# A change to a kernel

A Trainium2 kernel in Tile for eight cores. Each change is traced through the code before it is run; then its result is given, and at the end why.

## The inputs

From the reference program:

~~~python
kernel_name = 'mk_conv_seq_d2_conv_nchw512_r2_0c22c0'
~~~

The reference program's inputs, by name, type and shape, before any split over the cores:

~~~text
x: bfloat16 [4, 256, 32, 32]
L0_conv_Wb: bfloat16 [256, 256]
L0_conv_Wc: bfloat16 [256, 256]
L0_conv_Wd: bfloat16 [256, 256]
L0_conv_gamma: bfloat16 [1]
L1_conv_gamma: bfloat16 [256]
L1_conv_beta: bfloat16 [256]
L1_conv_wq: bfloat16 [256, 256]
L1_conv_bq: bfloat16 [256]
L1_conv_wk: bfloat16 [256, 256]
L1_conv_bk: bfloat16 [256]
L1_conv_wv: bfloat16 [256, 256]
L1_conv_bv: bfloat16 [256]
L1_conv_wp: bfloat16 [256, 256]
L1_conv_bp: bfloat16 [256]
~~~

## The kernel

This version passes the check below.

~~~python
import contextlib
from concourse import bass, mybir
from concourse.libnrt import (
    PhysicalAddress,
    get_dma_mask_from_physical,
    logical_to_physical_core_id,
)
BF = mybir.dt.bfloat16
F32 = mybir.dt.float32
I32 = mybir.dt.int32
ACT = mybir.ActivationFunctionType
ALU = mybir.AluOpType
AX = mybir.AxisListType
ET = mybir.EngineType
P = 128
GROUPS = [list(range(8))]
CHUNKS = [(0, 256), (256, 128), (384, 128)]
NORM2_MAX = 480.0
RECIP_MIN, RECIP_MAX = 1e-30, 1e24
def input_shard_spec():
    return {"x": (("core_a", "core_b"), None, None, None)}
def _phys(arm, rank):
    lg = arm.logical - arm.logical % 8 + rank
    return logical_to_physical_core_id(lg, arm.node_id_4)
def _route(arm, rank):
    ph = _phys(arm, rank)
    pa = PhysicalAddress.from_phys(ph, node_id=arm.node_id_4)
    mask = get_dma_mask_from_physical(arm.pa.phys, pa.phys)
    return dict(pid=pa.pnc, routing_id=pa.rid, dma_engine_mask=mask)
def _incs(arm, ranks):
    return sum(
        bin(get_dma_mask_from_physical(_phys(arm, r), arm.pa.phys)).count("1")
        for r in ranks
    )
def kernel(tc, ins, outs):
    nc = tc.nc
    x, out = ins["x"], outs[0]
    pe, act, dve, pool = nc.tensor, nc.scalar, nc.vector, nc.gpsimd
    Exp = ACT.Exp
    xv = x[0].rearrange("(t p) h w -> p t (h w)", p=P)
    ov = out[:, :, :, :].rearrange("b (t p) h w -> b p t (h w)", p=P)
    with contextlib.ExitStack() as es:
        cst = es.enter_context(tc.tile_pool(name="cst", bufs=1))
        big = es.enter_context(tc.tile_pool(name="big", bufs=1))
        wk = es.enter_context(tc.tile_pool(name="wk", bufs=2))
        sm = es.enter_context(tc.tile_pool(name="sm", bufs=4))
        psb = es.enter_context(
            tc.tile_pool(name="psb", bufs=2, space=bass.MemoryType.PSUM)
        )
        psm = es.enter_context(
            tc.tile_pool(name="psm", bufs=4, space=bass.MemoryType.PSUM)
        )
        def mm(*a, **k):
            k.setdefault("skip_group_check", True)
            return pe.matmul(*a, **k)
        st_p = cst.tile([P, 4], F32, name="st_p")
        kp = big.tile([P, 2, 512], BF, name="kp")
        vp = big.tile([P, 4, 4, 65], BF, name="vp")
        fl8 = cst.tile([1, 8, 1], F32, name="fl8")
        gats = [
            [big.tile([P, 2, 2, 2, w], BF, name="gat%d%d" % (c, sd)) for sd in range(2)]
            for c, (n0, w) in enumerate(CHUNKS)
        ]
        fx1p = big.tile([P, 2, 512], BF, name="fx1p")
        fgat = big.tile([P, 8, 1024], BF, name="fgat")
        def wload(name, eng):
            t = big.tile([P, 2, 256], BF, name="n_" + name)
            eng.dma_start(
                out=t[:], in_=ins[name][:, :].rearrange("(t p) c -> p t c", p=P)
            )
            return t
        wb = wload("L0_conv_Wb", act)
        wc = wload("L0_conv_Wc", act)
        xs = big.tile([P, 2, 1024], BF, name="xs")
        act.dma_start(out=xs[:, :, 0:512], in_=xv[:, :, 0:512])
        act.preload_act_table_set("natural_log_exp_and_others")
        half = nc.sync.partition_id() % 2
        xq = big.tile([P, 2, 512], BF, name="xq")
        def qload(c):
            n0, w = CHUNKS[c]
            at = nc.sync.snap(half * w + 2 * n0)
            nc.sync.dma_start(out=xq[:, :, n0 : n0 + w], in_=xv[:, :, bass.ds(at, w)])
        qload(0)
        wd = wload("L0_conv_Wd", nc.sync)
        nc.sync.dma_start(out=xs[:, :, 512:1024], in_=xv[:, :, 512:1024])
        for c in range(1, len(CHUNKS)):
            qload(c)
        wq = wload("L1_conv_wq", nc.sync)
        wkk = wload("L1_conv_wk", nc.sync)
        wv = wload("L1_conv_wv", nc.sync)
        wp = wload("L1_conv_wp", nc.sync)
        with contextlib.ExitStack() as es2:
            cc = es2.enter_context(
                tc.collective(
                    replica_groups=GROUPS,
                    shared_outs=[st_p[:], kp[:], vp[:], fl8[:], fx1p[:], fgat[:]]
                    + [g[:] for gg in gats for g in gg],
                    sems=8 + 2 * len(CHUNKS),
                )
            )
            es2.enter_context(
                tc.manual_schedule(engines={ET.PE, ET.Activation, ET.DVE, ET.Pool})
            )
            s_st, s_k0, s_k1, s_v0, s_v1, s_fl, s_f0, s_f1 = cc.sems[:8]
            s_g = cc.sems[8:]
            wz = cst.tile([P, 512], BF, name="wz")
            dve.memset(wz[:], 0.0)
            avg = cst.tile([P, P], F32, name="avg")
            dve.memset(avg[:], 1.0 / P)
            ident = cst.tile([P, P], BF, name="ident")
            pool.memset(ident[:], 1.0)
            pool.affine_select(
                out=ident[:], in_=ident[:], compare_op=ALU.is_equal, fill=0.0, base=0,
                pattern=[[-1, P]], channel_multiplier=1,
            )
            g0b = cst.tile([P, 1], BF, name="g0b")
            pool.dma_start(
                out=g0b[:], in_=ins["L0_conv_gamma"][:].partition_broadcast(P)
            )
            dT = big.tile([P, 8, 257], BF, name="dT")
            pool.memset(dT[:, :, 256:257], 1.0)
            grp = cst.tile([P, 16, 8], F32, name="grp")
            pool.memset(grp[:], 1.0 / 8192)
            pool.affine_select(
                out=grp[:], in_=grp[:], compare_op=ALU.is_ge, fill=0.0, base=0,
                pattern=[[-8, 16], [0, 8]], channel_multiplier=1,
            )
            pool.affine_select(
                out=grp[:], in_=grp[:], compare_op=ALU.is_ge, fill=0.0, base=7,
                pattern=[[8, 16], [0, 8]], channel_multiplier=-1,
            )
            vrow = cst.tile([12, P], BF, name="vrow")
            for i, n in enumerate(["gamma", "beta", "bq", "bk", "bv", "bp"]):
                pool.dma_start(
                    out=vrow[2 * i : 2 * i + 2, :],
                    in_=ins["L1_conv_" + n][:].rearrange("(t p) -> t p", p=P),
                )
            ind = cst.tile([P, 2, 1], BF, name="ind")
            pool.memset(ind[:], 0.0)
            pool.memset(ind[0:64, 0:1, :], 1.0)
            pool.memset(ind[64:128, 1:2, :], 1.0)
            eps = cst.tile([P, 1], F32, name="eps")
            pool.memset(eps[:], 1e-5)
            ones = cst.tile([P, 1], F32, name="ones")
            pool.memset(ones[:], 1.0)
            v = big.tile([P, 4, 4, 65], BF, name="v")
            pool.memset(v[:, :, :, 64:65], 1.0)
            def spin(n):
                wps = psm.tile([P, 512], F32, name="wps", tag="m")
                for i in range(n):
                    mm(wps[:], wz[:, 0:P], wz[:], start=True, stop=True)
            spin(6)
            def copy(eng, o, i):
                (act.copy if eng is act else dve.tensor_copy)(out=o, in_=i)
            def wtrans(w, name, eng):
                ps = psm.tile([P, 2, 256], BF, name="ps_wt", tag="m")
                for ot in range(2):
                    for ct in range(2):
                        pe.transpose(
                            ps[:, ct, ot * P : (ot + 1) * P],
                            w[:, ot, ct * P : (ct + 1) * P],
                            ident[:],
                        )
                t = big.tile([P, 2, 256], BF, name="t_" + name)
                if eng is None:
                    return t, ps
                copy(eng, t[:], ps[:])
                return t
            a_sb = big.tile([P, 2, 256], BF, name="a_sb")
            for ct in range(2):
                aps = psm.tile([P, 256], F32, name="aps", tag="m")
                for ot in range(2):
                    mm(
                        aps[:], wb[:, ot, ct * P : (ct + 1) * P], wc[:, ot, :],
                        start=(ot == 0), stop=(ot == 1),
                    )
                copy((dve, act)[ct], a_sb[:, ct, :], aps[:])
            z = big.tile([P, 2, 512], BF, name="z")
            def Z(hf, ea, eb):
                n = slice(256 * hf, 256 * hf + 256)
                for mt in range(2):
                    zp = psm.tile([P, 256], F32, name="zp", tag="m")
                    for ct in range(2):
                        mm(
                            zp[:], a_sb[:, ct, mt * P : (mt + 1) * P], xq[:, ct, n],
                            start=(ct == 0), stop=(ct == 1),
                        )
                    copy((ea, eb)[mt], z[:, mt, n], zp[:])
            g0 = cst.tile([P, 1], F32, name="g0")
            dps = psm.tile([P, 2, 256], BF, name="dps", tag="m")
            wdT = big.tile([P, 2, 256], BF, name="wdT")
            def WDT():
                for ot in range(2):
                    for ct in range(2):
                        pe.transpose(
                            dps[:, ct, ot * P : (ot + 1) * P],
                            wd[:, ot, ct * P : (ct + 1) * P], ident[:],
                        )
                dve.tensor_copy(out=g0[:], in_=g0b[:])
                dve.tensor_scalar(
                    out=wdT[:], in0=dps[:], scalar1=g0[:], scalar2=None, op0=ALU.mult
                )
            def DT(jp, eng):
                dp = psm.tile([P, 2, 256], F32, name="dp", tag="m")
                for jj in range(2):
                    j = 2 * jp + jj
                    for ct in range(2):
                        mm(
                            dp[:, jj, :], xs[:, ct, j * P : (j + 1) * P], wdT[:, ct, :],
                            start=(ct == 0), stop=(ct == 1),
                        )
                copy(eng, dT[:, 2 * jp : 2 * jp + 2, 0:256], dp[:])
            x1 = big.tile([P, 2, 512], BF, name="x1")
            junk = big.tile([P, 2, P], BF, name="junk")
            sta = cst.tile([P, 4, 4], F32, name="sta")
            shift = cst.tile([P, 1], F32, name="shift")
            rs4 = cst.tile([P, 4], F32, name="rs4")
            ex, accL, ats, xas = {}, {}, {}, {}
            def SHIFT():
                sp = psm.tile([P, P], F32, name="sh", tag="m")
                for ct in range(2):
                    mm(sp[:], xs[:, ct, 0:P], z[:, ct, 0:P], start=(ct == 0), stop=(ct == 1))
                nmx = cst.tile([P, 1], F32, name="nmx0")
                dve.reduce_max(out=nmx[:], in_=sp[:], axis=AX.X, negate=True)
                return nmx
            def SHIFT2(nmx):
                sp = psm.tile([P, 1], F32, name="sh2", tag="m")
                mm(sp[:], avg[:], nmx[:], start=True, stop=True)
                dve.tensor_copy(out=shift[:], in_=sp[:])
            def L0S(s, mid=None):
                hf, m0 = s // 2, 4 * (s % 2)
                sp = psb.tile([P, 4, 256], F32, name="sp", tag="b")
                for jj in range(4):
                    j = m0 + jj
                    for ct in range(2):
                        mm(
                            sp[:, jj, :], xs[:, ct, j * P : (j + 1) * P],
                            z[:, ct, 256 * hf : 256 * hf + 256],
                            start=(ct == 0), stop=(ct == 1),
                        )
                    if mid and jj == 1:
                        mid()
                e = ex[s] = wk.tile([P, 4, 256], BF, name="ex")
                act.activation(out=e[:], in_=sp[:], func=Exp, bias=shift[:])
            def L0PV(s):
                hf, m0 = s // 2, 4 * (s % 2)
                for ii in range(2):
                    i = 2 * hf + ii
                    if m0 == 0:
                        accL[i] = psm.tile([P, 257], F32, name="accL", tag="m")
                    for jj in range(4):
                        mm(
                            accL[i][:], ex[s][:, jj, ii * P : (ii + 1) * P],
                            dT[:, m0 + jj, :], start=(m0 + jj == 0), stop=(m0 + jj == 7),
                        )
            def L0N(i, eng):
                dve.reciprocal(out=rs4[:, i : i + 1], in_=accL[i][:, 256:257])
                at = ats[i] = wk.tile([P, 256], BF, name="at")
                if eng is act:
                    act.activation(
                        out=at[:], in_=accL[i][:, 0:256], func=ACT.Copy,
                        scale=rs4[:, i : i + 1],
                    )
                else:
                    dve.tensor_scalar(
                        out=at[:], in0=accL[i][:, 0:256], scalar1=rs4[:, i : i + 1],
                        scalar2=None, op0=ALU.mult,
                    )
            def L0X(i, pl, tag):
                n = slice(i * P, (i + 1) * P)
                xas[i] = []
                for ct in range(2):
                    xa = pl.tile([P, P], F32, name="xa", tag=tag)
                    mm(xa[:], ident[:], xq[:, ct, n], start=True, stop=False)
                    xas[i].append(xa)
            def L0A(i):
                n = slice(i * P, (i + 1) * P)
                xa = xas[i]
                for ct in range(2):
                    mm(
                        xa[ct][:], ats[i][:, ct * P : (ct + 1) * P], ident[:],
                        start=False, stop=True,
                    )
                for ct in range(2):
                    dve.tensor_scalar(
                        out=x1[:, ct, n], in0=xa[ct][:], scalar1=1.0, scalar2=0.0,
                        op0=ALU.mult, op1=ALU.add, accum_out=sta[:, ct, i : i + 1],
                    )
                    act.activation(
                        out=junk[:, 1 - ct, :], in_=xa[1 - ct][:], func=ACT.Square,
                        accum_out=sta[:, 3 - ct, i : i + 1],
                    )
            Z(0, dve, act)
            WDT()
            nmx = SHIFT()
            L0S(0, lambda: SHIFT2(nmx))
            DT(0, dve)
            Z(1, act, act)
            L0S(1)
            DT(1, dve)
            DT(2, dve)
            DT(3, dve)
            L0PV(0)
            L0S(2)
            L0PV(1)
            L0N(0, dve)
            L0N(1, dve)
            L0S(3)
            L0X(0, psm, "m")
            L0A(0)
            L0X(1, psm, "m")
            L0A(1)
            L0PV(2)
            wqT = wtrans(wq, "wq", dve)
            L0PV(3)
            L0N(2, act)
            L0N(3, dve)
            spin(2)
            L0X(2, psb, "b")
            L0X(3, psm, "m")
            L0A(2)
            L0A(3)
            st_o = cst.tile([P, 4], F32, name="st_o")
            dve.tensor_reduce(out=st_o[:], in_=sta[:], axis=AX.X, op=ALU.add)
            def send_peer(dst, src, sem):
                for arm in tc.SwitchCoreId([ET.Pool], n=256):
                    cc.remote_dma(
                        dst, src, remote_sem=sem, **_route(arm, (arm.logical % 8) ^ 1)
                    )
            send_peer(st_p[:], st_o[:], s_st)
            vps = psm.tile([P, 12], BF, name="vps", tag="m")
            pe.transpose(vps[:], vrow[:], ident[:12, :12])
            vec = cst.tile([P, 6, 2], F32, name="vec")
            dve.tensor_copy(out=vec[:].rearrange("p a b -> p (a b)"), in_=vps[:])
            vecb = cst.tile([P, 6, 2], BF, name="vecb")
            dve.tensor_copy(out=vecb[:].rearrange("p a b -> p (a b)"), in_=vps[:])
            GA, BE, BQ, BK, BV, BP = range(6)
            wkT = wtrans(wkk, "wk", act)
            wvT = wtrans(wv, "wv", act)
            xg = big.tile([P, 2, 512], BF, name="xg")
            for ct in range(2):
                dve.tensor_scalar(
                    out=xg[:, ct, :], in0=x1[:, ct, :], scalar1=vec[:, GA, ct : ct + 1],
                    scalar2=None, op0=ALU.mult,
                )
            gps = psm.tile([P, 4], F32, name="gps", tag="m")
            grp2 = grp[:].rearrange("p a b -> p (a b)")
            mm(gps[:], grp2, st_o[:], start=True, stop=False)
            spin(2)
            cc.wait_inc(s_st, 16, acquire=[st_p[:]])
            mm(gps[:], grp2, st_p[:], start=False, stop=True)
            nvar = cst.tile([P, 2], F32, name="nvar")
            gmean = cst.tile([P, 2], F32, name="gmean")
            dve.tensor_copy(out=gmean[:], in_=gps[:, 0:2])
            for ct in range(2):
                dve.scalar_tensor_tensor(
                    out=nvar[:, ct : ct + 1], in0=gmean[:, ct : ct + 1],
                    scalar=gmean[:, ct : ct + 1], in1=gps[:, 2 + ct : 3 + ct],
                    op0=ALU.mult, op1=ALU.subtract,
                )
            mg = cst.tile([P, 2], F32, name="mg")
            dve.tensor_tensor(out=mg[:], in0=gmean[:], in1=vec[:, GA, :], op=ALU.mult)
            lnv = cst.tile([P, 2], F32, name="lnv")
            act.activation(out=lnv[:], in_=nvar[:], func=ACT.Ln, bias=eps[:], scale=-1.0)
            rstd = cst.tile([P, 2], F32, name="rstd")
            act.activation(out=rstd[:], in_=lnv[:], func=Exp, scale=-0.5)
            bps = psm.tile([P, 4, 2], F32, name="bps", tag="m")
            bias = cst.tile([P, 4, 2], F32, name="bias")
            for s, w in ((0, wqT), (1, wkT), (2, wvT)):
                for ot in range(2):
                    for ct in range(2):
                        mm(
                            bps[:, s, ot : ot + 1], w[:, ct, ot * P : (ot + 1) * P],
                            vecb[:, BE, ct : ct + 1],
                            start=(s == 0 and ot == 0 and ct == 0), stop=True,
                        )
            dve.tensor_tensor(
                out=bias[:, 0:3, :], in0=bps[:, 0:3, :], in1=vec[:, BQ : BV + 1, :], op=ALU.add
            )
            bvb = cst.tile([P, 2], BF, name="bvb")
            dve.tensor_copy(out=bvb[:], in_=bias[:, 2, :])
            spin(4)
            hn = big.tile([P, 2, 512], BF, name="hn")
            for hf in range(2):
                n = slice(256 * hf, 256 * hf + 256)
                for ct in range(2):
                    dve.tensor_scalar(
                        out=hn[:, ct, n], in0=xg[:, ct, n], scalar1=mg[:, ct : ct + 1],
                        scalar2=rstd[:, ct : ct + 1], op0=ALU.subtract, op1=ALU.mult,
                    )
            q = big.tile([P, 2, 512], BF, name="q")
            k = big.tile([P, 2, 512], BF, name="k")
            def proj(dst, w, b, hp, eng, lo=0, hi=512):
                pq = psm.tile([P, 512], F32, name="pq", tag="m")
                for ct in range(2):
                    mm(
                        pq[:, lo:hi], w[:, ct, hp * P : (hp + 1) * P], hn[:, ct, lo:hi],
                        start=(ct == 0), stop=(ct == 1),
                    )
                bb = bias[:, b, hp : hp + 1]
                if eng is act:
                    act.activation(
                        out=dst[:, hp, lo:hi], in_=pq[:, lo:hi], func=ACT.Identity, bias=bb
                    )
                else:
                    dve.tensor_scalar(
                        out=dst[:, hp, lo:hi], in0=pq[:, lo:hi], scalar1=bb, scalar2=None,
                        op0=ALU.add,
                    )
            def vproj(jp):
                pv = psm.tile([P, 2, 256], F32, name="pv", tag="m")
                for jj in range(2):
                    j = 2 * jp + jj
                    for ct in range(2):
                        mm(
                            pv[:, jj, :], hn[:, ct, j * P : (j + 1) * P], wvT[:, ct, :],
                            start=(ct == 0), stop=(ct == 1),
                        )
                dve.tensor_copy(
                    out=v[:, 2 * jp : 2 * jp + 2, :, 0:64],
                    in_=pv[:].rearrange("p a (h d) -> p a h d", h=4),
                )
            NC = len(CHUNKS)
            steps = []
            for c, (n0, w) in enumerate(CHUNKS):
                order = [(0, 0), (1, 0), (0, 1), (1, 1)]
                if c == NC - 1:
                    order = [(0, 0), (0, 1), (1, 0), (1, 1)]
                for hp, side in order:
                    nj = 512 // w
                    for j0 in range(0, 4, nj):
                        steps.append((c, hp, side, j0, nj))
            ids = [(c, hp if c == NC - 1 else 0) for c, hp, _, _, _ in steps]
            pts = {}
            def S(t):
                c, hp, side, j0, nj = steps[t]
                n0, w = CHUNKS[c]
                sp = psb.tile([P, 2, nj, w], F32, name="sp2", tag="b")
                ks = (k, kp)[side]
                for jj in range(nj):
                    j = j0 + jj
                    for h in range(2):
                        mm(
                            sp[:, h, jj, :],
                            ks[64 * h : 64 * h + 64, hp, j * P : (j + 1) * P],
                            q[64 * h : 64 * h + 64, hp, n0 : n0 + w],
                            start=True, stop=True,
                        )
                pt = pts[t] = wk.tile([P, 2, nj, w], BF, name="pt", tag="pt", bufs=4)
                act.activation(out=pt[:], in_=sp[:], func=Exp, scale=0.125)
            accs = {}
            def PV(t):
                c, hp, side, j0, nj = steps[t]
                n0, w = CHUNKS[c]
                g = ids[t][1]
                first = ids.index(ids[t]) == t
                last = t + 1 == len(steps) or ids[t + 1] != ids[t]
                split = c == NC - 1
                if first:
                    for i in range(w // P):
                        accs[c, g, i] = psm.tile(
                            [P, 2 if split else 4, 65], F32, name="acc", tag="m"
                        )
                vs = (v, vp)[side]
                for i in range(w // P):
                    for jj in range(nj):
                        for h in range(2):
                            mm(
                                accs[c, g, i][:, h if split else 2 * hp + h, :],
                                pts[t][:, h, jj, i * P : (i + 1) * P],
                                vs[:, j0 + jj, 2 * hp + h, :],
                                start=(first and jj == 0 and h == 0),
                                stop=(last and jj == nj - 1 and h == 1),
                            )
            at2s, ans = {}, {}
            def NORM(c, g, i):
                acc = accs[c, g, i]
                nh = 2 if c == NC - 1 else 4
                rc = sm.tile([P, nh, 1], F32, name="rc%d" % nh)
                dve.reciprocal(out=rc[:], in_=acc[:, :, 64:65])
                an = ans[c, g, i] = wk.tile([P, nh, 64], BF, name="an%d" % nh)
                dve.tensor_tensor(
                    out=an[:], in0=acc[:, :, 0:64],
                    in1=rc[:].to_broadcast([P, nh, 64]), op=ALU.mult,
                )
            def TR(c, g, i):
                an = ans[c, g, i][:].rearrange("p h d -> p (h d)")
                nt_ = 1 if c == NC - 1 else 2
                tp2 = psm.tile([P, nt_, P], BF, name="tp2", tag="m")
                for ct in range(nt_):
                    pe.transpose(tp2[:, ct, :], an[:, ct * P : (ct + 1) * P], ident[:])
                if (c, g) not in at2s:
                    at2s[c, g] = wk.tile([P, nt_, CHUNKS[c][1]], BF, name="at2_%d" % nt_)
                dve.tensor_copy(out=at2s[c, g][:, :, i * P : (i + 1) * P], in_=tp2[:])
            def rsc(c):
                return gats[c][0][:, 0, :, 0, :]
            def PROJ(c):
                n0, w = CHUNKS[c]
                pr = psm.tile([P, 2, w], F32, name="pr", tag="m")
                for ot in range(2):
                    for ct in range(2):
                        mm(
                            pr[:, ot, :], wpT[:, ct, ot * P : (ot + 1) * P],
                            at2s[c, 0][:, ct, :], start=(ct == 0), stop=(ct == 1),
                        )
                for ot in range(2):
                    dve.scalar_tensor_tensor(
                        out=rsc(c)[:, ot, :], in0=pr[:, ot, :], scalar=bias[:, 3, ot : ot + 1],
                        in1=x1[:, ot, n0 : n0 + w], op0=ALU.add, op1=ALU.add,
                    )
            prl = {}
            def PROJL(part):
                c = NC - 1
                n0, w = CHUNKS[c]
                if part == 0:
                    prl[0] = psb.tile([P, 2, 512], F32, name="prl", tag="b")
                    for ot in range(2):
                        mm(
                            prl[0][:, ot, 0:w], ident[:], x1[:, ot, n0 : n0 + w],
                            start=True, stop=False,
                        )
                for ot in range(2):
                    mm(
                        prl[0][:, ot, 0:w], wpT[:, part, ot * P : (ot + 1) * P],
                        at2s[c, part][:, 0, :], start=False, stop=(part == 1),
                    )
                if part == 1:
                    act.activation(
                        out=rsc(c)[:, 0, :], in_=prl[0][:, 0, 0:w], func=ACT.Identity,
                        bias=bias[:, 3, 0:1],
                    )
                    dve.tensor_scalar(
                        out=rsc(c)[:, 1, :], in0=prl[0][:, 1, 0:w], scalar1=bias[:, 3, 1:2],
                        scalar2=None, op0=ALU.add,
                    )
            def SEND(c, sa, sb):
                n0, w = CHUNKS[c]
                lastc = c == NC - 1
                engs = [ET.Pool, ET.SP] + ([ET.Activation] if lastc else [])
                for arm in tc.SwitchCoreId(engs, n=256):
                    rank = arm.logical % 8
                    if rank:
                        for t in range(2):
                            cc.remote_dma(
                                gats[c][rank // 4][:, rank // 2 % 2, t, rank % 2, :],
                                rsc(c)[:, t, :],
                                remote_sem=(sa, sb)[rank // 4], **_route(arm, 0),
                            )
                    else:
                        for sd, sem in ((0, sa), (1, sb)):
                            g = gats[c][sd]
                            eng = act if (lastc and sd == 0) else nc.sync
                            cc.wait_inc(
                                sem, 2 * _incs(arm, range(4 * sd + 1 - sd, 4 * sd + 4)),
                                acquire=[g[:]] if sd else [g[:, 0, :, 1, :], g[:, 1]],
                            )
                            for b in range(2):
                                eng.dma_start(
                                    out=ov[2 * sd + b][:, :, 2 * n0 : 2 * (n0 + w)],
                                    in_=g[:, b].rearrange("p t g n -> p t (g n)"),
                                )
            def check_scores():
                nps = psm.tile([P, 16, 2], F32, name="nps", tag="m")
                for a in range(2):
                    for hp in range(2):
                        for i in range(4):
                            mm(
                                nps[:, 8 * a + 4 * hp + i, :],
                                sq[:, a, hp, i * P : (i + 1) * P],
                                ind[:].rearrange("p a b -> p (a b)"),
                                start=(a == 0 and hp == 0 and i == 0), stop=True,
                            )
                okt = cst.tile([P, 32], F32, name="okt")
                cnt = cst.tile([P, 2], F32, name="cnt")
                dve.tensor_scalar(
                    out=okt[:], in0=nps[:].rearrange("p a b -> p (a b)"),
                    scalar1=NORM2_MAX, scalar2=0.0, op0=ALU.is_le, op1=ALU.add,
                    accum_out=cnt[:, 0:1],
                )
                cl = cst.tile([P, 4], F32, name="cl")
                dve.tensor_scalar(
                    out=cl[:], in0=rs4[:], scalar1=RECIP_MIN, scalar2=RECIP_MAX,
                    op0=ALU.max, op1=ALU.min,
                )
                ok4 = cst.tile([P, 4], F32, name="ok4")
                dve.scalar_tensor_tensor(
                    out=ok4[:], in0=cl[:], scalar=1.0, in1=rs4[:],
                    op0=ALU.mult, op1=ALU.is_equal, accum_out=cnt[:, 1:2],
                )
                return cnt
            proj(q, wqT, 0, 0, dve, 0, 256)
            proj(k, wkT, 1, 0, act, 0, 256)
            proj(k, wkT, 1, 0, dve, 256, 512)
            send_peer(kp[:, 0, :], k[:, 0, :], s_k0)
            S(0)
            proj(q, wqT, 0, 1, dve, 0, 256)
            S(1)
            proj(k, wkT, 1, 1, dve)
            send_peer(kp[:, 1, :], k[:, 1, :], s_k1)
            vproj(0)
            S(2)
            vproj(1)
            wpT = wtrans(wp, "wp", dve)
            send_peer(
                vp[:].rearrange("p a h d -> p (a h d)"),
                v[:].rearrange("p a h d -> p (a h d)"), s_v0,
            )
            S(3)
            PV(0)
            for ot in range(2):
                for ct in range(2):
                    mm(
                        bps[:, 3, ot : ot + 1], wpT[:, ct, ot * P : (ot + 1) * P],
                        bvb[:, ct : ct + 1], start=(ot == 0 and ct == 0), stop=True,
                    )
            dve.tensor_tensor(
                out=bias[:, 3, :], in0=bps[:, 3, :], in1=vec[:, BP, :], op=ALU.add
            )
            cc.wait_inc(s_k0, 16, acquire=[kp[:, 0, :]])
            cc.wait_inc(s_k1, 16, acquire=[kp[:, 1, :]])
            cc.wait_inc(s_v0, 16, acquire=[vp[:]])
            PV(1)
            nt = len(steps)
            todo = []
            for t in range(2, nt):
                if t + 2 < nt:
                    S(t + 2)
                PV(t)
                if t == 2:
                    proj(q, wqT, 0, 0, dve, 256, 512)
                    proj(q, wqT, 0, 1, dve, 256, 512)
                if t == 3:
                    sq = big.tile([P, 2, 2, 512], BF, name="sq")
                    for a, s in ((0, q), (1, k)):
                        dve.tensor_tensor(out=sq[:, a], in0=s[:], in1=s[:], op=ALU.mult)
                if todo:
                    todo.pop(0)()
                if t == 5:
                    cnt = check_scores()
                if t == 6:
                    cps = psm.tile([1, 1], F32, name="cps", tag="m")
                    mm(cps[:], cnt[:, 0:1], ones[:], start=True, stop=False)
                    mm(cps[:], cnt[:, 1:2], ones[:], start=False, stop=True)
                    fl = cst.tile([1, 1], F32, name="fl")
                    dve.tensor_copy(out=fl[:], in_=cps[:])
                    cc.remote_dma_broadcast_einops(
                        fl8[:], fl[:], remote_sem=s_fl, repeat="R p f -> S p R f"
                    )
                c, g = ids[t]
                if t + 1 == nt or ids[t + 1] != ids[t]:
                    n_i = CHUNKS[c][1] // P
                    for i in range(n_i):
                        NORM(c, g, i)
                    todo.append(lambda c=c, g=g, n_i=n_i: [TR(c, g, i) for i in range(n_i)])
                    if c < NC - 1:
                        def fin(c=c):
                            PROJ(c)
                            SEND(c, s_g[2 * c], s_g[2 * c + 1])
                        todo.append(fin)
            while len(todo) > 1:
                todo.pop(0)()
            PROJL(0)
            todo.pop(0)()
            PROJL(1)
            SEND(NC - 1, s_g[2 * NC - 2], s_g[2 * NC - 1])
            cc.wait_inc(s_fl, 16, acquire=[fl8[:]])
            tot = cst.tile([1, 1], F32, name="tot")
            dve.tensor_reduce(
                out=tot[:], in_=fl8[:].rearrange("p a b -> p (a b)"), axis=AX.X, op=ALU.add
            )
            bad = cst.tile([1, 1], I32, name="bad")
            dve.tensor_scalar(
                out=bad[:], in0=tot[:], scalar1=float(8 * P * 36), scalar2=None,
                op0=ALU.not_equal,
            )
~~~

## The check

Each version is built for the chip and then run in the instruction-level simulator with its race detector on. The run must end, and the outputs must be finite and agree with the reference within bounds. A version can fail by a data race, a semaphore race, a deadlock, NaN or inf, wrong values, a read of memory that it has not written, or a refusal by the build. The simulator fills memory that was never written with NaN and refuses most reads of bytes that still belong to an earlier tile. Tile gives a tile its slot at its first write; tiles of one tag take their slots in the order in which the code first writes them, while other ready work may be reordered; a deadlock over slots is found when the kernel is built.

## Change 1, to the kernel above

~~~diff
--- before.py
+++ after.py
@@ -54,6 +54,7 @@
             k.setdefault("skip_group_check", True)
             return pe.matmul(*a, **k)
         st_p = cst.tile([P, 4], F32, name="st_p")
+        dTp = big.tile([P, 4, 257], BF, name="dTp")
         kp = big.tile([P, 2, 512], BF, name="kp")
         vp = big.tile([P, 4, 4, 65], BF, name="vp")
         fl8 = cst.tile([1, 8, 1], F32, name="fl8")
@@ -71,20 +72,20 @@
             return t
         wb = wload("L0_conv_Wb", act)
         wc = wload("L0_conv_Wc", act)
-        xs = big.tile([P, 2, 1024], BF, name="xs")
-        act.dma_start(out=xs[:, :, 0:512], in_=xv[:, :, 0:512])
         act.preload_act_table_set("natural_log_exp_and_others")
         half = nc.sync.partition_id() % 2
         xq = big.tile([P, 2, 512], BF, name="xq")
-        def qload(c):
+        xp = big.tile([P, 2, 512], BF, name="xp")
+        def xload(t, c, peer):
             n0, w = CHUNKS[c]
-            at = nc.sync.snap(half * w + 2 * n0)
-            nc.sync.dma_start(out=xq[:, :, n0 : n0 + w], in_=xv[:, :, bass.ds(at, w)])
-        qload(0)
+            at = nc.sync.snap(2 * n0 + w - half * w if peer else half * w + 2 * n0)
+            nc.sync.dma_start(out=t[:, :, n0 : n0 + w], in_=xv[:, :, bass.ds(at, w)])
+        xload(xq, 0, False)
         wd = wload("L0_conv_Wd", nc.sync)
-        nc.sync.dma_start(out=xs[:, :, 512:1024], in_=xv[:, :, 512:1024])
         for c in range(1, len(CHUNKS)):
-            qload(c)
+            xload(xq, c, False)
+        for c in range(len(CHUNKS)):
+            xload(xp, c, True)
         wq = wload("L1_conv_wq", nc.sync)
         wkk = wload("L1_conv_wk", nc.sync)
         wv = wload("L1_conv_wv", nc.sync)
@@ -93,16 +94,16 @@
             cc = es2.enter_context(
                 tc.collective(
                     replica_groups=GROUPS,
-                    shared_outs=[st_p[:], kp[:], vp[:], fl8[:], fx1p[:], fgat[:]]
+                    shared_outs=[st_p[:], dTp[:], kp[:], vp[:], fl8[:], fx1p[:], fgat[:]]
                     + [g[:] for gg in gats for g in gg],
-                    sems=8 + 2 * len(CHUNKS),
+                    sems=9 + 2 * len(CHUNKS),
                 )
             )
             es2.enter_context(
                 tc.manual_schedule(engines={ET.PE, ET.Activation, ET.DVE, ET.Pool})
             )
-            s_st, s_k0, s_k1, s_v0, s_v1, s_fl, s_f0, s_f1 = cc.sems[:8]
-            s_g = cc.sems[8:]
+            s_st, s_k0, s_k1, s_v0, s_v1, s_fl, s_f0, s_f1, s_dT = cc.sems[:9]
+            s_g = cc.sems[9:]
             wz = cst.tile([P, 512], BF, name="wz")
             dve.memset(wz[:], 0.0)
             avg = cst.tile([P, P], F32, name="avg")
@@ -117,7 +118,7 @@
             pool.dma_start(
                 out=g0b[:], in_=ins["L0_conv_gamma"][:].partition_broadcast(P)
             )
-            dT = big.tile([P, 8, 257], BF, name="dT")
+            dT = big.tile([P, 4, 257], BF, name="dT")
             pool.memset(dT[:, :, 256:257], 1.0)
             grp = cst.tile([P, 16, 8], F32, name="grp")
             pool.memset(grp[:], 1.0 / 8192)
@@ -150,6 +151,11 @@
                 for i in range(n):
                     mm(wps[:], wz[:, 0:P], wz[:], start=True, stop=True)
             spin(6)
+            def send_peer(dst, src, sem):
+                for arm in tc.SwitchCoreId([ET.Pool], n=256):
+                    cc.remote_dma(
+                        dst, src, remote_sem=sem, **_route(arm, (arm.logical % 8) ^ 1)
+                    )
             def copy(eng, o, i):
                 (act.copy if eng is act else dve.tensor_copy)(out=o, in_=i)
             def wtrans(w, name, eng):
@@ -196,6 +202,7 @@
                             dps[:, ct, ot * P : (ot + 1) * P],
                             wd[:, ot, ct * P : (ct + 1) * P], ident[:],
                         )
+            def WDT2():
                 dve.tensor_copy(out=g0[:], in_=g0b[:])
                 dve.tensor_scalar(
                     out=wdT[:], in0=dps[:], scalar1=g0[:], scalar2=None, op0=ALU.mult
@@ -206,7 +213,7 @@
                     j = 2 * jp + jj
                     for ct in range(2):
                         mm(
-                            dp[:, jj, :], xs[:, ct, j * P : (j + 1) * P], wdT[:, ct, :],
+                            dp[:, jj, :], xq[:, ct, j * P : (j + 1) * P], wdT[:, ct, :],
                             start=(ct == 0), stop=(ct == 1),
                         )
                 copy(eng, dT[:, 2 * jp : 2 * jp + 2, 0:256], dp[:])
@@ -219,7 +226,7 @@
             def SHIFT():
                 sp = psm.tile([P, P], F32, name="sh", tag="m")
                 for ct in range(2):
-                    mm(sp[:], xs[:, ct, 0:P], z[:, ct, 0:P], start=(ct == 0), stop=(ct == 1))
+                    mm(sp[:], xq[:, ct, 0:P], z[:, ct, 0:P], start=(ct == 0), stop=(ct == 1))
                 nmx = cst.tile([P, 1], F32, name="nmx0")
                 dve.reduce_max(out=nmx[:], in_=sp[:], axis=AX.X, negate=True)
                 return nmx
@@ -227,23 +234,21 @@
                 sp = psm.tile([P, 1], F32, name="sh2", tag="m")
                 mm(sp[:], avg[:], nmx[:], start=True, stop=True)
                 dve.tensor_copy(out=shift[:], in_=sp[:])
-            def L0S(s, mid=None):
-                hf, m0 = s // 2, 4 * (s % 2)
+            def L0S(s):
+                hf, xk = s // 2, (xq, xp)[s % 2]
                 sp = psb.tile([P, 4, 256], F32, name="sp", tag="b")
-                for jj in range(4):
-                    j = m0 + jj
-                    for ct in range(2):
-                        mm(
-                            sp[:, jj, :], xs[:, ct, j * P : (j + 1) * P],
+                for j in range(4):
+                    for ct in range(2):
+                        mm(
+                            sp[:, j, :], xk[:, ct, j * P : (j + 1) * P],
                             z[:, ct, 256 * hf : 256 * hf + 256],
                             start=(ct == 0), stop=(ct == 1),
                         )
-                    if mid and jj == 1:
-                        mid()
                 e = ex[s] = wk.tile([P, 4, 256], BF, name="ex")
                 act.activation(out=e[:], in_=sp[:], func=Exp, bias=shift[:])
             def L0PV(s):
                 hf, m0 = s // 2, 4 * (s % 2)
+                d = (dT, dTp)[s % 2]
                 for ii in range(2):
                     i = 2 * hf + ii
                     if m0 == 0:
@@ -251,7 +256,7 @@
                     for jj in range(4):
                         mm(
                             accL[i][:], ex[s][:, jj, ii * P : (ii + 1) * P],
-                            dT[:, m0 + jj, :], start=(m0 + jj == 0), stop=(m0 + jj == 7),
+                            d[:, jj, :], start=(m0 + jj == 0), stop=(m0 + jj == 7),
                         )
             def L0N(i, eng):
                 dve.reciprocal(out=rs4[:, i : i + 1], in_=accL[i][:, 256:257])
@@ -293,13 +298,17 @@
             Z(0, dve, act)
             WDT()
             nmx = SHIFT()
-            L0S(0, lambda: SHIFT2(nmx))
+            L0S(0)
+            WDT2()
+            SHIFT2(nmx)
             DT(0, dve)
+            DT(1, dve)
             Z(1, act, act)
+            send_peer(
+                dTp[:].rearrange("p a b -> p (a b)"), dT[:].rearrange("p a b -> p (a b)"), s_dT
+            )
+            cc.wait_inc(s_dT, 16, acquire=[dTp[:]])
             L0S(1)
-            DT(1, dve)
-            DT(2, dve)
-            DT(3, dve)
             L0PV(0)
             L0S(2)
             L0PV(1)
@@ -308,25 +317,20 @@
             L0S(3)
             L0X(0, psm, "m")
             L0A(0)
+            L0PV(2)
             L0X(1, psm, "m")
             L0A(1)
-            L0PV(2)
-            wqT = wtrans(wq, "wq", dve)
+            L0X(2, psb, "b")
             L0PV(3)
             L0N(2, act)
-            L0N(3, dve)
-            spin(2)
-            L0X(2, psb, "b")
+            L0N(3, act)
+            wqT = wtrans(wq, "wq", dve)
+            spin(1)
+            L0A(2)
             L0X(3, psm, "m")
-            L0A(2)
             L0A(3)
             st_o = cst.tile([P, 4], F32, name="st_o")
             dve.tensor_reduce(out=st_o[:], in_=sta[:], axis=AX.X, op=ALU.add)
-            def send_peer(dst, src, sem):
-                for arm in tc.SwitchCoreId([ET.Pool], n=256):
-                    cc.remote_dma(
-                        dst, src, remote_sem=sem, **_route(arm, (arm.logical % 8) ^ 1)
-                    )
             send_peer(st_p[:], st_o[:], s_st)
             vps = psm.tile([P, 12], BF, name="vps", tag="m")
             pe.transpose(vps[:], vrow[:], ident[:12, :12])
@@ -446,7 +450,7 @@
                             q[64 * h : 64 * h + 64, hp, n0 : n0 + w],
                             start=True, stop=True,
                         )
-                pt = pts[t] = wk.tile([P, 2, nj, w], BF, name="pt", tag="pt", bufs=4)
+                pt = pts[t] = wk.tile([P, 2, nj, w], BF, name="pt", tag="pt", bufs=7)
                 act.activation(out=pt[:], in_=sp[:], func=Exp, scale=0.125)
             accs = {}
             def PV(t):
@@ -549,7 +553,7 @@
                     else:
                         for sd, sem in ((0, sa), (1, sb)):
                             g = gats[c][sd]
-                            eng = act if (lastc and sd == 0) else nc.sync
+                            eng = pool if c == 1 else act if (lastc and sd == 0) else nc.sync
                             cc.wait_inc(
                                 sem, 2 * _incs(arm, range(4 * sd + 1 - sd, 4 * sd + 4)),
                                 acquire=[g[:]] if sd else [g[:, 0, :, 1, :], g[:, 1]],
@@ -588,81 +592,98 @@
                     op0=ALU.mult, op1=ALU.is_equal, accum_out=cnt[:, 1:2],
                 )
                 return cnt
-            proj(q, wqT, 0, 0, dve, 0, 256)
-            proj(k, wkT, 1, 0, act, 0, 256)
+            def bias_p():
+                for ot in range(2):
+                    for ct in range(2):
+                        mm(
+                            bps[:, 3, ot : ot + 1], wpT[:, ct, ot * P : (ot + 1) * P],
+                            bvb[:, ct : ct + 1], start=(ot == 0 and ct == 0), stop=True,
+                        )
+                dve.tensor_tensor(
+                    out=bias[:, 3, :], in0=bps[:, 3, :], in1=vec[:, BP, :], op=ALU.add
+                )
+            proj(q, wqT, 0, 0, act, 0, 256)
+            proj(k, wkT, 1, 0, dve, 0, 256)
             proj(k, wkT, 1, 0, dve, 256, 512)
             send_peer(kp[:, 0, :], k[:, 0, :], s_k0)
             S(0)
             proj(q, wqT, 0, 1, dve, 0, 256)
+            proj(k, wkT, 1, 1, dve, 0, 256)
             S(1)
-            proj(k, wkT, 1, 1, dve)
+            proj(k, wkT, 1, 1, dve, 256, 512)
             send_peer(kp[:, 1, :], k[:, 1, :], s_k1)
+            S(2)
             vproj(0)
-            S(2)
+            S(3)
             vproj(1)
-            wpT = wtrans(wp, "wp", dve)
             send_peer(
                 vp[:].rearrange("p a h d -> p (a h d)"),
                 v[:].rearrange("p a h d -> p (a h d)"), s_v0,
             )
-            S(3)
-            PV(0)
-            for ot in range(2):
-                for ct in range(2):
-                    mm(
-                        bps[:, 3, ot : ot + 1], wpT[:, ct, ot * P : (ot + 1) * P],
-                        bvb[:, ct : ct + 1], start=(ot == 0 and ct == 0), stop=True,
-                    )
-            dve.tensor_tensor(
-                out=bias[:, 3, :], in0=bps[:, 3, :], in1=vec[:, BP, :], op=ALU.add
-            )
+            wpT = wtrans(wp, "wp", dve)
             cc.wait_inc(s_k0, 16, acquire=[kp[:, 0, :]])
             cc.wait_inc(s_k1, 16, acquire=[kp[:, 1, :]])
             cc.wait_inc(s_v0, 16, acquire=[vp[:]])
+            S(4)
+            PV(0)
+            bias_p()
+            S(5)
             PV(1)
-            nt = len(steps)
-            todo = []
-            for t in range(2, nt):
-                if t + 2 < nt:
-                    S(t + 2)
-                PV(t)
-                if t == 2:
-                    proj(q, wqT, 0, 0, dve, 256, 512)
-                    proj(q, wqT, 0, 1, dve, 256, 512)
-                if t == 3:
-                    sq = big.tile([P, 2, 2, 512], BF, name="sq")
-                    for a, s in ((0, q), (1, k)):
-                        dve.tensor_tensor(out=sq[:, a], in0=s[:], in1=s[:], op=ALU.mult)
-                if todo:
-                    todo.pop(0)()
-                if t == 5:
-                    cnt = check_scores()
-                if t == 6:
-                    cps = psm.tile([1, 1], F32, name="cps", tag="m")
-                    mm(cps[:], cnt[:, 0:1], ones[:], start=True, stop=False)
-                    mm(cps[:], cnt[:, 1:2], ones[:], start=False, stop=True)
-                    fl = cst.tile([1, 1], F32, name="fl")
-                    dve.tensor_copy(out=fl[:], in_=cps[:])
-                    cc.remote_dma_broadcast_einops(
-                        fl8[:], fl[:], remote_sem=s_fl, repeat="R p f -> S p R f"
-                    )
-                c, g = ids[t]
-                if t + 1 == nt or ids[t + 1] != ids[t]:
-                    n_i = CHUNKS[c][1] // P
-                    for i in range(n_i):
-                        NORM(c, g, i)
-                    todo.append(lambda c=c, g=g, n_i=n_i: [TR(c, g, i) for i in range(n_i)])
-                    if c < NC - 1:
-                        def fin(c=c):
-                            PROJ(c)
-                            SEND(c, s_g[2 * c], s_g[2 * c + 1])
-                        todo.append(fin)
-            while len(todo) > 1:
-                todo.pop(0)()
+            sq = big.tile([P, 2, 2, 512], BF, name="sq")
+            dve.tensor_tensor(out=sq[:, 1], in0=k[:], in1=k[:], op=ALU.mult)
+            S(6)
+            PV(2)
+            proj(q, wqT, 0, 0, dve, 256, 512)
+            S(7)
+            PV(3)
+            proj(q, wqT, 0, 1, dve, 256, 512)
+            S(8)
+            PV(4)
+            dve.tensor_tensor(out=sq[:, 0], in0=q[:], in1=q[:], op=ALU.mult)
+            PV(5)
+            S(9)
+            PV(6)
+            S(10)
+            PV(7)
+            NORM(0, 0, 0)
+            NORM(0, 0, 1)
+            S(11)
+            PV(8)
+            TR(0, 0, 0)
+            TR(0, 0, 1)
+            S(12)
+            PV(9)
+            PROJ(0)
+            SEND(0, s_g[0], s_g[1])
+            cnt = check_scores()
+            S(13)
+            PV(10)
+            S(14)
+            PV(11)
+            NORM(1, 0, 0)
+            cps = psm.tile([1, 1], F32, name="cps", tag="m")
+            mm(cps[:], cnt[:, 0:1], ones[:], start=True, stop=False)
+            mm(cps[:], cnt[:, 1:2], ones[:], start=False, stop=True)
+            fl = cst.tile([1, 1], F32, name="fl")
+            dve.tensor_copy(out=fl[:], in_=cps[:])
+            cc.remote_dma_broadcast_einops(
+                fl8[:], fl[:], remote_sem=s_fl, repeat="R p f -> S p R f"
+            )
+            S(15)
+            PV(12)
+            TR(1, 0, 0)
+            PV(13)
+            NORM(2, 0, 0)
+            PROJ(1)
+            SEND(1, s_g[2], s_g[3])
+            PV(14)
+            TR(2, 0, 0)
+            PV(15)
+            NORM(2, 1, 0)
             PROJL(0)
-            todo.pop(0)()
+            TR(2, 1, 0)
             PROJL(1)
-            SEND(NC - 1, s_g[2 * NC - 2], s_g[2 * NC - 1])
+            SEND(2, s_g[4], s_g[5])
             cc.wait_inc(s_fl, 16, acquire=[fl8[:]])
             tot = cst.tile([1, 1], F32, name="tot")
             dve.tensor_reduce(
~~~

### Trace

1. Hunks in diff order.
- New tile `dTp` [P, 4, 257] BF in `big`, a shared out.
- Loads: `xs` is removed. `xload` fills `xq` (own half) and the new `xp` (peer half) through a snapped SP offset.
- Semaphores: `sems` goes from 8+6 to 9+6, adding `s_dT`; `s_g` becomes `cc.sems[9:]`.
- `dT` shrinks from 8 to 4 key blocks.
- `send_peer` is defined earlier.
- `WDT` is split; `WDT2` writes `g0` and `wdT` from `dps`.
- `DT`, `SHIFT` read `xq` in place of `xs`.
- `L0S` loses `mid` and picks `(xq, xp)[s % 2]`; `L0PV` picks `(dT, dTp)[s % 2]`.
- Main L0 sequence reordered: `L0S(0)`, `WDT2()`, `SHIFT2(nmx)`, `DT`, `Z(1)`, send and wait on `s_dT`, `L0S(1)`, then other moves in tags "m" and "b".
- `pt` goes from 4 to 7 slots.
- In `SEND`, chunk 1 stores from `pool`.
- The step loop is written out by hand, with `bias_p`, `sq`, NORM, TR, PROJ and SEND placed explicitly.

2. Loads. Is each key column covered once? CHUNKS are (0,256), (256,128), (384,128). With half=0, `xq` takes x columns 0..255, 512..639 and 768..895. `2*n0 + w - half*w` gives `xp` 256..511, 640..767 and 896..1023. With half=1 the two swap. The largest end is 768+128+128 = 1024, in bounds. `xload(xp, c, True)` for all three chunks writes all of `xp` before `L0S(1)` reads it. No use of `xs` is left: `SHIFT`, `DT` and `L0S` all moved. Closed.

3. Peer dT. The peer's `dT` block j is made from its `xq` block j, whose columns equal this core's `xp` block j. So `ex[1]` (keys from `xp`) times `dTp[:, jj, :]` pairs the right keys. `DT(0)` and `DT(1)` write blocks 0..3, columns 0..255, and `pool.memset(dT[:, :, 256:257], 1.0)` writes the ones column, all before the send. Source and destination are both 4*257 = 1028 elements. Each core sends before `cc.wait_inc(s_dT, 16, acquire=[dTp[:]])`, so the pair does not wait in a circle. The 16 matches the other `send_peer` waits with the same route. `cc.sems[:9]` unpacks nine names, and six remain for `s_g[0]`..`s_g[5]`. Closed.

4. `WDT` split. `dps` is written by the transposes in `WDT()` and read in `WDT2()`. Between them only `sh` takes an "m" slot, so two of four are held. `wdT` is written by `WDT2()` before `DT(0)` reads it. Closed.

5. `L0S` and the shift. Who writes `shift` before its first read?
Before the change, the call was `L0S(0, lambda: SHIFT2(nmx))`. Inside it `if mid and jj == 1: mid()` ran `dve.tensor_copy(out=shift[:], in_=sp[:])` between the matmuls, ahead of the exponential at the end of `L0S`.
Now the code runs `nmx = SHIFT()`, `L0S(0)`, `WDT2()`, `SHIFT2(nmx)`. First trip, s=0: hf=0, `xk = xq`, eight matmuls into `sp`, then `act.activation(out=e[:], in_=sp[:], func=Exp, bias=shift[:])`. That statement is traced inside `L0S(0)`. The only writer of `shift` is in `SHIFT2`, traced two calls later.

6. Does anything else write `shift`, or could the scheduler move the copy ahead? `shift = cst.tile([P, 1], F32, name="shift")` only declares it; no memset or DMA names it. `SHIFT()` writes `nmx0`, not `shift`. Dependencies come from the traced access order, so the later copy is a write after the activation's read, and would be held behind it. ACT and DVE are also under `tc.manual_schedule`. A tile obtains its slot at its first write, so at this read `shift` has no written bytes and not even a slot. For s=1..3 the read follows `SHIFT2` and would be sound; s=0 is the one that fails, on every core.

7. Remaining L0 slot walk. Tag "m": `accL` 0 and 1 are freed by `L0N(0)` and `L0N(1)`. `L0X(0)` holds two until `L0A(0)`; `L0PV(2)` takes two; `L0X(1)` brings the count to four, its slots being freed by `L0A(0)`, which is earlier. `L0A(1)` frees two before `wqT`. Tag "b": `L0X(2)` takes the slots of `L0S(2)` and `L0S(3)`, whose exponentials are earlier. `ex[2]` reuses `ex[0]` after `L0PV(0)`, and `ex[3]` reuses `ex[1]` after `L0PV(1)`. No slot cycle.

8. Hand-written steps. Steps 0..7 are chunk 0 (two key blocks each), 8..11 chunk 1, 12..15 chunk 2. `S(1)` reads `k` hp 0 at 256:512, already projected. `S(2)` reads hp 1 at 0:256, and `S(3)` reads 256:512, projected after `S(1)`. `S(4)` first reads `kp`, after the three waits. `S(8)` reads `q` hp 0 from 256, projected after `PV(2)`; `S(9)` reads hp 1, projected after `PV(3)`. At most five `pt` tiles are live (0..4 at `S(4)`), under seven. `sq[:, 0]` and `sq[:, 1]` are both written before `check_scores()`. `PV(7)`, `PV(11)`, `PV(13)` and `PV(15)` end their groups, and each NORM follows. Closed.

9. PSUM in the attention part. `bps` stays live until `bias_p()`; with two accumulators that makes three "m" slots. In `bias_p`, the first matmul's start clears the bank's bits, ct=1 adds onto the first output, and ot=1 finds its bit clear and overwrites, as the Trainium skill's PSUM page describes. `bias[:, 3, :]` is written well before `PROJ(0)`. Closed.

10. `SEND(1)` stores with `pool`, an engine already in `engs`. Source and destination are SBUF and DRAM in one dtype, with no PSUM operand. The wait with its acquire precedes the store, and the output columns 512..767 are chunk 1's own. The flag broadcast now follows `SEND(0)`, but no core waits for `s_fl` until the end. Closed.

11. Weighing. The peer exchange, slots and attention order close. The fault of steps 5 and 6 stands on every schedule and every core: the first Exp takes its bias from `shift` before any instruction has written it. The simulator would see NaN there if it went on, but the unwritten read itself comes first. The forecast is a read of memory never written, met at `L0S(0)`, with NaN on the way as the lesser alternative.

Verdict before the run: it reads memory that it has not written, or goes out of bounds (chance of passing: 3 in 100).

### Result

The version read memory that it had not written, or went out of bounds.

~~~text
concourse.bass_interp.WorkerFailure: Worker process crashed during simulation: 1 (exit code 1), 2 (exit code 1), 3 (exit code 1), 4 (exit code 1), 5 (exit code 1), 6 (exit code 1), 7 (exit code 1), 8 (exit code 1)
Worker 1 raised RuntimeError: Attempt to read data for sbuf tensor shift_210 (id: 46) accessed memory that's uninitialized
(The other workers' errors are in this exception's `raised`, and on stderr.)
~~~

## Trying a fix

Steps 5 and 6 already found this fault. The uninitialized sbuf tensor `shift_210` of the message is the tile `shift`, read as `bias=shift[:]` in `L0S(0)` before `SHIFT2(nmx)` fills it. The message prints the same crash for workers 1 to 8, which fits a fault on every core.

~~~diff
--- before.py
+++ after.py
@@ -299,7 +299,7 @@
             WDT()
             nmx = SHIFT()
+            SHIFT2(nmx)
             L0S(0)
             WDT2()
-            SHIFT2(nmx)
             DT(0, dve)
             DT(1, dve)
~~~

`SHIFT2(nmx)` needs only `avg` and `nmx`, both written earlier, and now fills `shift` before the first Exp. Its tile `sh2` takes a third slot of tag "m" beside `dps` and `sh`, within four. `WDT2()` still precedes `DT(0)`. The risk is a fault hidden behind this early one, in the `s_dT` exchange, the slots of the reordered L0 part or the Pool stores. A recount of these finds none, so a pass is likely. Chance of passing: 87 in 100.

The patched version passed the check.

The pass confirms that `shift` was the only fault the check met; the patched version was not run on a chip. The patch cures it, but the score matmuls of `L0S(0)` now queue behind the `sh2` matmul, which waits for `reduce_max`, an overlap given up. Calling `SHIFT2(nmx)` inside `L0S`, before the Exp, would keep it. "The same crash for workers 1 to 8" is too much: all show exit code 1, but the RuntimeError is printed for Worker 1 alone.

## Why change 1 failed

In straight code like this, a read that is to get a value written to a tile needs that write traced before it: dependencies follow the traced order, so a later copy is a write after that read, not its source. The code gives that order. The kernel before the change was protected by its callback, `L0S(0, lambda: SHIFT2(nmx))`, which ran inside the helper ahead of the Exp.

On a chip (not run) the Trainium skill's ScalarE page gives `func(scale * in + bias)`, so the bias would be leftover SBUF bytes. `ex[0]` would carry that factor while `ex[1]`, summed into the same accumulators, uses the real shift. The factor would not cancel in the normalisation.

The trace in hindsight. Step 5 decided it, and step 6 ruled out another writer; both hold. Recounted: eight score matmuls, 4*257 = 1028 elements, 9+6 semaphores, and five live `pt` tiles at most all hold. The message settles that the unwritten read is met before any NaN. The pass of the patched version agrees with the closings of steps 2 to 4 and 7 to 10, since it keeps the peer exchange and the hand-written steps and only moves `sh2` ahead of `L0S(0)`. The trace named no second fault, and the run showed none.

To carry over. When a callback that writes an operand is taken out of a helper and called by the caller instead, find the helper's first read of that operand and check that a write of the bytes it reads is traced before it on the first call.
